# A change to a kernel

A Trainium2 kernel in raw Bass. Each change is traced through the code before it is run; then its result is given, and at the end why.

## The inputs

From the reference program:

~~~python
kernel_name = 'mk_dlrm_tower_d1_rec_r8_a581c6'
~~~

The reference program's inputs, by name, type and shape:

~~~text
r_dense_features: float32 [2048, 128]
ids: int32 [2048, 26]
tbl_0: float32 [1250, 128]
tbl_1: float32 [125000, 128]
tbl_2: float32 [12500, 128]
tbl_3: float32 [1250, 128]
tbl_4: float32 [1000, 128]
tbl_5: float32 [1250, 128]
tbl_6: float32 [1250, 128]
tbl_7: float32 [12500, 128]
tbl_8: float32 [1250, 128]
tbl_9: float32 [1000, 128]
tbl_10: float32 [1250, 128]
tbl_11: float32 [1000, 128]
tbl_12: float32 [1000, 128]
tbl_13: float32 [12500, 128]
tbl_14: float32 [1000, 128]
tbl_15: float32 [1250, 128]
tbl_16: float32 [1250, 128]
tbl_17: float32 [12500, 128]
tbl_18: float32 [12500, 128]
tbl_19: float32 [1250, 128]
tbl_20: float32 [1000, 128]
tbl_21: float32 [1000, 128]
tbl_22: float32 [1250, 128]
tbl_23: float32 [12500, 128]
tbl_24: float32 [12500, 128]
tbl_25: float32 [1000, 128]
W_top1: float32 [607, 512]
b_top1: float32 [512]
W_top2: float32 [512, 256]
b_top2: float32 [256]
W_top3: float32 [256, 1]
~~~

## The kernel

This version passes the check below.

~~~python
from contextlib import ExitStack
import concourse.bass as bass
from concourse import mybir
BATCH, DIM = 2048, 128
ROWS = (1250, 125000, 12500, 1250, 1000, 1250, 1250, 12500, 1250, 1000, 1250, 1000, 1000, 12500, 1000, 1250,
        1250, 12500, 12500, 1250, 1000, 1000, 1250, 12500, 12500, 1000)
FIELDS = len(ROWS)
SHORT, LONG = 1000, 1250
LONGS = [f for f in range(FIELDS) if ROWS[f] == LONG][:1]
ONE_HOT = [f for f in range(FIELDS) if ROWS[f] == SHORT] + LONGS
GATHERED = [f for f in range(FIELDS) if f not in ONE_HOT]
PART_ROWS = 125
EVEN_ROWS = PART_ROWS // 16 * 16
VECTORS = FIELDS + 1
DENSE = VECTORS - 1
PAIRS = VECTORS * (VECTORS - 1) // 2
DELTAS = VECTORS // 2
TILE = 128
TILES = 2
CHUNK = TILES * TILE
CHUNKS = BATCH // CHUNK
ALL_TILES = CHUNKS * TILES
LAST = CHUNKS - 1
BANK = 512
QUADS = 4
STRIP = 32
PRODUCT_ROWS = STRIP * (QUADS - 1) + VECTORS
COUPLE = 2
WIDE = COUPLE * VECTORS
COUPLE_ROWS = COUPLE * STRIP
CHUNK_GROUPS = CHUNK // QUADS
STEP_GROUPS = 8
TILE_STEPS = TILE // QUADS // STEP_GROUPS
CHUNK_STEPS = TILES * TILE_STEPS
BATCH_SIZES = (4, 4, 3, 3, 3)
TILE_ROWS = len(GATHERED)
TILE_BATCHES = len(BATCH_SIZES)
assert sum(BATCH_SIZES) == TILE_ROWS
CHUNK_BATCHES = TILES * TILE_BATCHES
RING = TILES * TILE_ROWS
TILE_SLOTS = 3
PAIR = BANK // CHUNK
HOT = len(ONE_HOT)
HOT_PAIRS = -(-HOT // PAIR)
WIDTHS = [min(PAIR, HOT - PAIR * j) for j in range(HOT_PAIRS)]
PARTS = [ROWS[ONE_HOT[PAIR * j]] // PART_ROWS for j in range(HOT_PAIRS)]
FIRST_PART = [sum(WIDTHS[n] * PARTS[n] for n in range(j)) for j in range(HOT_PAIRS + 1)]
FIRST_MASK = [sum(PARTS[:j]) for j in range(HOT_PAIRS + 1)]
MASKS = FIRST_MASK[-1]
COPIED_PARTS = 2 * BANK // DIM
MASK_RING = 8
ID_RING = 5
BANKS = 4
assert CHUNK_STEPS == 2 * BANKS and STEP_GROUPS * WIDE <= BANK
KINDS = [ROWS[SHORT_] // PART_ROWS for SHORT_ in (ONE_HOT[0], ONE_HOT[-1])]
HIDDEN1, HIDDEN2 = 512, 256
PAIR_TILES = 3
PAIR_ROWS = PAIRS // PAIR_TILES
KTILES = PAIR_TILES + 1
MTILES1, MTILES2 = HIDDEN1 // 128, HIDDEN2 // 128
HALVES = 2
HALF = CHUNK // HALVES
HALF_GROUPS = CHUNK_GROUPS // HALVES
Y_ROWS = STRIP + 1
WRAP = VECTORS + DELTAS - 1
SLOT = QUADS * CHUNK_GROUPS
SLOTS = VECTORS * WRAP + (VECTORS + 1) * (VECTORS - 1) + 1
FIRST_SLOT = VECTORS * (WRAP - DELTAS)
QUAD_DMAS = 2
SCRATCH_DMAS = QUAD_DMAS * QUADS
def tile_batch(b):
    first = sum(BATCH_SIZES[:b])
    return range(first, first + BATCH_SIZES[b])
def batch_of_row(g):
    tile, v = divmod(g, TILE_ROWS)
    return tile * TILE_BATCHES + max(b for b in range(TILE_BATCHES) if tile_batch(b)[0] <= v)
def part_of(h, k):
    j, m = divmod(h, PAIR)
    return FIRST_PART[j] + m * PARTS[j] + k
def build(nc, dense, ids, ids_of_field, tables, w1, b1, w2, b2, w3, out):
    fp32, fp32r, int32 = mybir.dt.float32, mybir.dt.float32r, mybir.dt.int32
    ALU, ACT = mybir.AluOpType, mybir.ActivationFunctionType
    scratch = [nc.dram_tensor(f"scratch{n}", (SLOTS, QUADS, CHUNK_GROUPS), fp32, kind="Internal").ap()
               for n in range(2)]
    with ExitStack() as ctx:
        def sb(name, shape, dt=fp32):
            return ctx.enter_context(nc.sbuf_tensor(name, shape, dt))
        def ps(name, shape):
            return ctx.enter_context(nc.psum_tensor(name, shape, fp32))
        def sem(name):
            return ctx.enter_context(nc.semaphore(name))
        identity = sb("identity", [128, 128])
        row_of_int = sb("row_of_int", [128, sum(KINDS)], int32)
        ids_sb = sb("ids_sb", [TILE, ALL_TILES, FIELDS], int32)
        hot_ids = sb("hot_ids", [128, ID_RING, PAIR * CHUNK], int32)
        masks = sb("masks", [PART_ROWS, MASK_RING, PAIR * CHUNK], fp32r)
        high = sb("high", [PART_ROWS, FIRST_PART[-1], DIM], fp32r)
        low = sb("low", [PART_ROWS, FIRST_PART[-1], DIM], fp32r)
        rows = sb("rows", [TILE, RING, DIM])
        vectors = sb("vectors", [DIM, TILE_SLOTS * TILE, STRIP])
        products = sb("products", [128, WIDE, CHUNK_GROUPS])
        dense_sb = sb("dense_sb", [DIM, 2, CHUNK])
        features = sb("features", [128, KTILES, CHUNK])
        w1_sb = sb("w1_sb", [128, KTILES, HIDDEN1])
        w2_sb = sb("w2_sb", [128, MTILES1, HIDDEN2])
        w3_sb = sb("w3_sb", [128, MTILES2])
        b1_sb = sb("b1_sb", [128, MTILES1])
        b2_sb = sb("b2_sb", [128, MTILES2])
        hidden1 = sb("hidden1", [128, MTILES1, CHUNK])
        hidden2 = sb("hidden2", [128, MTILES2, CHUNK])
        w1_again = hidden2[:, :, :].rearrange("p m n -> p (m n)")
        spare = ((vectors[:, 2 * TILE:3 * TILE, :].rearrange("p s v -> p (s v)"), (0, 1, 8)),
                 (products[:, :, :].rearrange("p x g -> p (x g)"), (2,)),
                 (w2_sb[:, :, :].rearrange("p k n -> p (k n)"), (3,)),
                 (w1_sb[:, :, :].rearrange("p k n -> p (k n)"), (4, 5)),
                 (features[:, :, :].rearrange("p k n -> p (k n)"), (6,)),
                 (hidden1[:, :, :].rearrange("p k n -> p (k n)"), (7,)))
        def stage(h):
            for place, hs in spare:
                if h in hs:
                    at = sum(PARTS[before // PAIR] for before in hs[:hs.index(h)]) * DIM
                    return place[:, at:at + PARTS[h // PAIR] * DIM].rearrange("p (k d) -> p k d", d=DIM)
        moved = ps("moved", [128, BANK])
        banks = ps("banks", [128, BANKS, BANK])
        mlp = ps("mlp", [128, 2, BANK])
        copied = mlp[:, :, :].rearrange("p a b -> p (a b)").rearrange("p (k d) -> p k d", d=DIM)
        row_of = ps("row_of", [128, BANK])
        ids_loaded = [sem(f"ids_loaded{n}") for n in range(2)]
        hot_ids_loaded = [sem(f"hot_ids_loaded{n}") for n in range(ID_RING)]
        dense_loaded = [sem(f"dense_loaded{n}") for n in range(2)]
        table_loaded = [sem(f"table_loaded{n}") for n in range(HOT)]
        weights_loaded = sem("weights_loaded")
        constants_made = sem("constants_made")
        pads_cleared = sem("pads_cleared")
        rows_loaded = [sem(f"rows_loaded{b}") for b in range(CHUNK_BATCHES)]
        rows_numbered = sem("rows_numbered")
        high_made = sem("high_made")
        table_copied = sem("table_copied")
        low_made = sem("low_made")
        weights_summed = sem("weights_summed")
        mask_made = sem("mask_made")
        mask_used = sem("mask_used")
        pair_kept = sem("pair_kept")
        dense_placed = sem("dense_placed")
        dense_kept = sem("dense_kept")
        batch_ready = sem("batch_ready")
        batch_kept = sem("batch_kept")
        step_ready = sem("step_ready")
        step_kept = sem("step_kept")
        scratch_written = sem("scratch_written")
        last_written = sem("last_written")
        pairs_loaded = sem("pairs_loaded")
        half_loaded = [sem(f"half_loaded{n}") for n in range(HALVES)]
        first_ready = sem("first_ready")
        first_kept = sem("first_kept")
        second_ready = sem("second_ready")
        second_kept = sem("second_kept")
        y_ready = sem("y_ready")
        y_kept = sem("y_kept")
        out_written = sem("out_written")
        WEIGHTS = 7
        CONSTANTS = 4
        def of_tile(t):
            return t % TILE_SLOTS * TILE
        def of_chunk(c, v, count):
            first, second = of_tile(TILES * c), of_tile(TILES * c + 1)
            whole = vectors[:, first:first + 1, v:v + 1]
            return bass.AP(whole.tensor, whole.offset,
                           [list(whole.ap[0]), [1, count], [(second - first) * STRIP, TILES], [STRIP, TILE]])
        def write_quad(engine, c, q, written, half=None):
            groups = slice(0, CHUNK_GROUPS) if half is None else groups_of(half)
            own = VECTORS * (COUPLE - 1 - q % COUPLE)
            at = q * CHUNK_GROUPS if half is None else half * HALF + q * HALF_GROUPS
            for rows_, columns, slot in (
                ((0, VECTORS - 1), (0, VECTORS - 1), VECTORS * (WRAP - VECTORS + 1)),
                ((DELTAS + 1, VECTORS), (VECTORS - DELTAS, VECTORS), (VECTORS + 1) * (DELTAS + 1)),
            ):
                height, width = rows_[1] - rows_[0], columns[1] - columns[0]
                into = bass.AP(scratch[c % 2].tensor, slot * SLOT + at,
                               [[(VECTORS + 1) * SLOT, height], [VECTORS * SLOT, width],
                                [1, groups.stop - groups.start]])
                engine.dma_start(into, products[STRIP * q + rows_[0]:STRIP * q + rows_[1],
                                                 own + columns[0]:own + columns[1], groups])\
                    .then_inc(written, 16)
        def groups_of(half):
            return slice(half * HALF_GROUPS, (half + 1) * HALF_GROUPS)
        def samples_of(half):
            return slice(half * HALF, (half + 1) * HALF)
        block = ctx.enter_context(nc.Block())
        @block.sync
        def _(sp):
            def load_ids(n, tiles):
                sp.dma_start(ids_sb[:, tiles, :],
                             ids[tiles.start * TILE:tiles.stop * TILE, :].rearrange("(t p) f -> p t f", p=TILE))\
                    .then_inc(ids_loaded[n], 16)
            def load_table(h):
                table, parts = tables[ONE_HOT[h]], PARTS[h // PAIR]
                for p in (slice(0, EVEN_ROWS), slice(EVEN_ROWS, PART_ROWS)):
                    sp.dma_start(stage(h)[p, :, :],
                                 table[p.start * parts:p.stop * parts, :].rearrange("(p k) d -> p k d", k=parts))\
                        .then_inc(table_loaded[h], 16)
            def load_hot_ids(c, j):
                n = c * HOT_PAIRS + j
                if c >= CHUNKS:
                    return
                if n >= ID_RING:
                    c_, j_ = divmod(n - ID_RING, HOT_PAIRS)
                    sp.wait_ge(mask_made, c_ * MASKS + FIRST_MASK[j_ + 1])
                first, size = j * PAIR * CHUNK, WIDTHS[j] * CHUNK
                sp.dma_start(hot_ids[:, n % ID_RING, 0:size],
                             ids_of_field[c:c + 1, first:first + size].broadcast_to([128, size])).then_inc(hot_ids_loaded[n % ID_RING], 16)
            def load_dense(c):
                if c >= CHUNKS:
                    return
                if c >= 2:
                    sp.wait_ge(dense_kept, c - 1)
                sp.dma_start(dense_sb[:, c % 2, :], dense[c * DIM:(c + 1) * DIM, :]).then_inc(dense_loaded[c % 2], 16)
            def write_products(c):
                sp.wait_ge(step_kept, (c + 1) * CHUNK_STEPS)
                if c >= 2:
                    sp.wait_ge(pairs_loaded, 16 * (c - 1))
                for q in range(QUADS):
                    write_quad(sp, c, q, scratch_written)
            def load_pairs(c):
                sp.wait_ge(scratch_written, 16 * SCRATCH_DMAS * (c + 1))
                if c:
                    sp.wait_ge(first_ready, MTILES1 * c)
                sp.dma_start(features[0:PAIR_ROWS, 0:PAIR_TILES, :],
                             scratch[c % 2][FIRST_SLOT:FIRST_SLOT + PAIRS, :, :]
                             .rearrange("(k p) q g -> p k (q g)", p=PAIR_ROWS)).then_inc(pairs_loaded, 16)
            def store_y(c):
                if c < 0:
                    return
                sp.wait_ge(y_kept, c + 1)
                for half in range(HALVES):
                    first = c * CHUNK + half * HALF
                    sp.dma_start(out[first:first + HALF, :].rearrange("b o -> o b"),
                                 hidden2[half * STRIP:half * STRIP + 1, 1, 0:HALF]).then_inc(out_written, 16)
            def write_last(half):
                sp.wait_ge(step_kept, LAST * CHUNK_STEPS + (half + 1) * TILE_STEPS)
                if half == 0:
                    sp.wait_ge(pairs_loaded, 16 * (LAST - 1))
                for q in range(QUADS if half == 0 else QUADS // 2):
                    write_quad(sp, LAST, q, scratch_written, half)
            def load_last(half):
                if half:
                    sp.wait_ge(scratch_written, 16 * (SCRATCH_DMAS * (LAST + 2) - QUADS // 2 * QUAD_DMAS))
                    sp.wait_ge(last_written, 16 * QUADS // 2 * QUAD_DMAS)
                else:
                    sp.wait_ge(scratch_written, 16 * SCRATCH_DMAS * (LAST + 1))
                    sp.wait_ge(first_ready, MTILES1 * LAST)
                sp.dma_start(features[0:PAIR_ROWS, 0:PAIR_TILES, samples_of(half)],
                             scratch[LAST % 2][FIRST_SLOT:FIRST_SLOT + PAIRS, :, :]
                             .rearrange("(k p) q g -> p k (q g)", p=PAIR_ROWS)[:, :, samples_of(half)])\
                    .then_inc(half_loaded[half], 16)
            def store_last(half):
                first = LAST * CHUNK + half * HALF
                sp.wait_ge(y_kept, LAST + half + 1)
                sp.dma_start(out[first:first + HALF, :].rearrange("b o -> o b"),
                             hidden2[0:1, 1, samples_of(half)]).then_inc(out_written, 16)
            load_ids(0, slice(0, TILES))
            load_hot_ids(0, 0)
            load_table(0)
            load_table(1)
            load_table(2)
            load_hot_ids(0, 1)
            load_table(3)
            load_table(4)
            load_hot_ids(0, 2)
            load_table(5)
            load_table(6)
            load_hot_ids(0, 3)
            load_table(7)
            load_table(8)
            load_hot_ids(0, 4)
            load_dense(0)
            load_ids(1, slice(TILES, ALL_TILES))
            for j in range(HOT_PAIRS):
                load_hot_ids(1, j)
            load_dense(1)
            sp.wait_ge(low_made, HOT)
            sp.wait_ge(mask_used, MASKS + 1)
            for into, source in (
                (w1_sb[0:PAIR_ROWS, 0:PAIR_TILES, :], w1[0:PAIRS, :].rearrange("(k p) n -> p k n", p=PAIR_ROWS)),
                (w1_sb[:, PAIR_TILES, :], w1[PAIRS:PAIRS + DIM, :]),
                (w1_again, w1[PAIRS + DIM:PAIRS + 2 * DIM, :]),
                (w2_sb[:, :, :], w2.rearrange("(k p) n -> p k n", p=128)),
                (w3_sb[:, :], w3),
                (b1_sb[:, :], b1),
                (b2_sb[:, :], b2),
            ):
                sp.dma_start(into, source).then_inc(weights_loaded, 16)
            def chunk(i):
                write_products(i - 1)
                load_pairs(i - 1)
                load_hot_ids(i + 1, 0)
                load_hot_ids(i + 1, 1)
                load_dense(i + 1)
                store_y(i - 2)
                load_hot_ids(i + 1, 2)
                load_hot_ids(i + 1, 3)
                load_hot_ids(i + 1, 4)
            for i in range(1, CHUNKS):
                chunk(i)
            write_last(0)
            load_last(0)
            store_y(LAST - 1)
            write_last(1)
            load_last(1)
            store_last(0)
            store_last(1)
            sp.wait_ge(out_written, 16 * HALVES * CHUNKS)
        @block.gpsimd
        def _(pool):
            nc.gpsimd.memset(identity[:, :], 0.0).then_inc(constants_made, 1)
            for n, parts in enumerate(KINDS):
                first = sum(KINDS[:n])
                nc.gpsimd.iota(row_of_int[:, first:first + parts], pattern=[[1, parts]], base=0,
                               channel_multiplier=parts)\
                    .then_inc(constants_made, 1)
            pool.wait_ge(constants_made, CONSTANTS - 1)
            nc.gpsimd.affine_select(out=identity[:, :], in_=identity[:, :], compare_op=ALU.not_equal, fill=1.0,
                                    base=0, pattern=[[-1, 128]], channel_multiplier=1).then_inc(constants_made, 1)
            def gather(tile, b):
                last = tile * TILE_ROWS + tile_batch(b)[-1]
                if last >= RING:
                    pool.wait_ge(batch_ready, batch_of_row(last - RING) + 1)
                for v in tile_batch(b):
                    f = GATHERED[v]
                    pool.indirect_dma_start(
                        rows[:, (tile * TILE_ROWS + v) % RING, :], None, tables[f][:, :],
                        bass.IndirectOffsetOnAxis(ap=ids_sb[:, tile, f:f + 1], axis=0),
                    ).then_inc(rows_loaded[tile % TILES * TILE_BATCHES + b], 16)
            for tile in range(ALL_TILES):
                if tile == 0:
                    pool.wait_ge(ids_loaded[0], 16)
                if tile == TILES:
                    pool.wait_ge(ids_loaded[1], 16)
                for b in range(TILE_BATCHES):
                    gather(tile, b)
        @block.tensor
        def _(pe):
            def turn(t, b):
                if t >= ALL_TILES:
                    return
                n = t * TILE_BATCHES + b
                batch = tile_batch(b)
                pe.wait_ge(rows_loaded[t % TILES * TILE_BATCHES + b], (t // TILES + 1) * 16 * len(batch))
                if n:
                    pe.wait_ge(batch_kept, n)
                for m, v in enumerate(batch):
                    last = nc.tensor.transpose(moved[:, m * TILE:(m + 1) * TILE],
                                               rows[:, (t * TILE_ROWS + v) % RING, :], identity[:, :])
                last.then_inc(batch_ready, 1)
            def look_up(c, j):
                if c == 0:
                    pe.wait_ge(low_made, PAIR * j + WIDTHS[j])
                elif j < BANKS:
                    pe.wait_ge(step_kept, c * CHUNK_STEPS - BANKS + j + 1)
                if j >= BANKS:
                    pe.wait_ge(pair_kept, c * HOT_PAIRS + j - BANKS + 1)
                for k in range(PARTS[j]):
                    mask = c * MASKS + FIRST_MASK[j] + k
                    pe.wait_ge(mask_made, mask + 1)
                    for m in range(WIDTHS[j]):
                        for part in (high, low):
                            last = nc.tensor.matmul(banks[:, j % BANKS, m * CHUNK:(m + 1) * CHUNK], part[:, part_of(j * PAIR + m, k), :],
                                                    masks[:, mask % MASK_RING, m * CHUNK:(m + 1) * CHUNK],
                                                    start=(part is high and m == 0 and k == 0),
                                                    stop=(part is low and m == WIDTHS[j] - 1 and k == PARTS[j] - 1))
                    last.then_inc(mask_used, 1)
            def multiply(c, s):
                if s == 0:
                    pe.wait_ge(batch_kept, c * CHUNK_BATCHES + TILE_BATCHES)
                    pe.wait_ge(pair_kept, (c + 1) * HOT_PAIRS)
                    pe.wait_ge(dense_placed, c + 1)
                    pe.wait_ge(pads_cleared, min(c + 1, 2))
                if s == TILE_STEPS:
                    pe.wait_ge(batch_kept, (c + 1) * CHUNK_BATCHES)
                if s >= BANKS:
                    pe.wait_ge(step_kept, c * CHUNK_STEPS + s - BANKS + 1)
                t, of_step = divmod(s, TILE_STEPS)
                for g in range(STEP_GROUPS):
                    at = of_tile(c * TILES + t) + (of_step * STEP_GROUPS + g) * QUADS
                    for q in range(0, QUADS, COUPLE):
                        to = q * STRIP
                        last = nc.tensor.matmul(banks[to:to + COUPLE_ROWS, s % BANKS, g * WIDE:(g + 1) * WIDE],
                                                vectors[:, at + q:at + q + COUPLE, :],
                                                vectors[:, at + q:at + q + COUPLE, 0:VECTORS],
                                                start=True, stop=True, tile_position=(0, to))
                last.then_inc(step_ready, 1)
            def first_layer(c, m):
                if c < 0:
                    return
                if m == 0:
                    pe.wait_ge(pairs_loaded, 16 * (c + 1))
                    pe.wait_ge(dense_kept, c + 1)
                    if c == 0:
                        pe.wait_ge(weights_summed, 1)
                    else:
                        pe.wait_ge(second_kept, MTILES2 * c)
                        pe.wait_ge(y_kept, c)
                if m >= 2:
                    pe.wait_ge(first_kept, MTILES1 * c + m - 1)
                for k in range(KTILES):
                    height = PAIR_ROWS if k < PAIR_TILES else DIM
                    last = nc.tensor.matmul(mlp[:, m % 2, 0:CHUNK], w1_sb[0:height, k, m * 128:(m + 1) * 128],
                                            features[0:height, k, :], start=(k == 0), stop=(k == KTILES - 1))
                last.then_inc(first_ready, 1)
            def second_layer(c, m):
                if c < 0:
                    return
                if m == 0:
                    pe.wait_ge(first_kept, MTILES1 * (c + 1))
                for k in range(MTILES1):
                    last = nc.tensor.matmul(mlp[:, m, 0:CHUNK], w2_sb[:, k, m * 128:(m + 1) * 128], hidden1[:, k, :],
                                            start=(k == 0), stop=(k == MTILES1 - 1))
                last.then_inc(second_ready, 1)
            def last_layer(c):
                if c < 0:
                    return
                for m in range(MTILES2):
                    pe.wait_ge(second_kept, MTILES2 * c + m + 1)
                    for half in range(HALVES):
                        to = half * STRIP
                        last = nc.tensor.matmul(mlp[to:to + 1, 0, 0:HALF], w3_sb[:, m:m + 1],
                                                hidden2[:, m, :].rearrange("d (q g) -> d q g", q=QUADS)[:, :, groups_of(half)],
                                                start=(m == 0), stop=(m == MTILES2 - 1),
                                                tile_position=(0, to))
                last.then_inc(y_ready, 1)
            def first_of_half(half, m):
                firsts, seconds = MTILES1 * (LAST + half), MTILES2 * (LAST + half)
                if m == 0:
                    pe.wait_ge(half_loaded[half], 16)
                    if half == 0:
                        pe.wait_ge(dense_kept, CHUNKS)
                        pe.wait_ge(second_kept, seconds)
                        pe.wait_ge(y_kept, LAST)
                if m >= 2:
                    pe.wait_ge(first_kept, firsts + m - 1)
                for k in range(KTILES):
                    height = PAIR_ROWS if k < PAIR_TILES else DIM
                    last = nc.tensor.matmul(mlp[:, m % 2, 0:HALF], w1_sb[0:height, k, m * 128:(m + 1) * 128],
                                            features[0:height, k, samples_of(half)],
                                            start=(k == 0), stop=(k == KTILES - 1))
                last.then_inc(first_ready, 1)
            def rest_of_half(half):
                firsts, seconds = MTILES1 * (LAST + half), MTILES2 * (LAST + half)
                pe.wait_ge(step_kept, CHUNKS * CHUNK_STEPS)
                if half:
                    pe.wait_ge(second_kept, seconds)
                for k in range(MTILES1):
                    pe.wait_ge(first_kept, firsts + k + 1)
                    for m in range(MTILES2):
                        last = nc.tensor.matmul(banks[:, m, 0:HALF], w2_sb[:, k, m * 128:(m + 1) * 128],
                                                hidden1[:, k, samples_of(half)],
                                                start=(k == 0), stop=(k == MTILES1 - 1))
                        if k == MTILES1 - 1:
                            last.then_inc(second_ready, 1)
                if half:
                    pe.wait_ge(y_kept, LAST + half)
                for m in range(MTILES2):
                    pe.wait_ge(second_kept, seconds + m + 1)
                    last = nc.tensor.matmul(banks[0:1, MTILES2, 0:HALF], w3_sb[:, m:m + 1],
                                            hidden2[:, m, samples_of(half)],
                                            start=(m == 0), stop=(m == MTILES2 - 1))
                last.then_inc(y_ready, 1)
            def end():
                second_layer(LAST - 1, 1)
                last_layer(LAST - 1)
                turn(ALL_TILES - 1, TILE_BATCHES - 1)
                first_of_half(0, 0)
                multiply(LAST, 4)
                multiply(LAST, 5)
                first_of_half(0, 1)
                first_of_half(0, 2)
                multiply(LAST, 6)
                multiply(LAST, 7)
                first_of_half(0, 3)
                rest_of_half(0)
                for m in range(MTILES1):
                    first_of_half(1, m)
                rest_of_half(1)
            def first_chunk():
                look_up(0, 0)
                turn(0, 0)
                look_up(0, 1)
                turn(0, 1)
                look_up(0, 2)
                turn(0, 2)
                turn(0, 3)
                look_up(0, 3)
                turn(0, 4)
                turn(1, 0)
                look_up(0, 4)
                turn(1, 1)
                multiply(0, 0)
                multiply(0, 1)
                turn(1, 2)
                multiply(0, 2)
                multiply(0, 3)
                turn(1, 3)
                turn(1, 4)
                multiply(0, 4)
                multiply(0, 5)
                multiply(0, 6)
                multiply(0, 7)
                look_up(1, 0)
            def second_chunk():
                turn(2, 0)
                look_up(1, 1)
                turn(2, 1)
                look_up(1, 2)
                turn(2, 2)
                look_up(1, 3)
                turn(2, 3)
                look_up(1, 4)
                turn(2, 4)
                end_of_chunk(1)
            def chunk(i):
                a = TILES * i
                turn(a, 0)
                look_up(i, 1)
                last_layer(i - 2)
                turn(a, 1)
                look_up(i, 2)
                turn(a, 2)
                look_up(i, 3)
                turn(a, 3)
                look_up(i, 4)
                turn(a, 4)
                end_of_chunk(i)
            def end_of_chunk(i):
                b = TILES * i + 1
                first_layer(i - 1, 0)
                multiply(i, 0)
                multiply(i, 1)
                turn(b, 0)
                first_layer(i - 1, 1)
                multiply(i, 2)
                multiply(i, 3)
                turn(b, 1)
                first_layer(i - 1, 2)
                turn(b, 2)
                first_layer(i - 1, 3)
                turn(b, 3)
                second_layer(i - 1, 0)
                if i < LAST:
                    turn(b, 4)
                    second_layer(i - 1, 1)
                    multiply(i, 4)
                    multiply(i, 5)
                    multiply(i, 6)
                    multiply(i, 7)
                    look_up(i + 1, 0)
            pe.wait_ge(constants_made, CONSTANTS)
            first_chunk()
            second_chunk()
            for i in range(2, CHUNKS):
                chunk(i)
            end()
        @block.vector
        def _(dve):
            def split(h):
                dve.wait_ge(high_made, h + 1)
                dve.wait_ge(table_copied, h + 1)
                for first, last, whole in ((0, COPIED_PARTS, copied), (COPIED_PARTS, PARTS[h // PAIR], stage(h))):
                    if first < last:
                        p = slice(part_of(h, first), part_of(h, last))
                        done = nc.vector.tensor_tensor(low[:, p, :], whole[0:PART_ROWS, first:last, :],
                                                       high[:, p, :].bitcast(fp32), ALU.subtract)
                done.then_inc(low_made, 1)
            def make_masks(c, j, ks=None):
                n = c * HOT_PAIRS + j
                dve.wait_ge(hot_ids_loaded[n % ID_RING], 16 * (n // ID_RING + 1))
                for k in ks or range(PARTS[j]):
                    mask = c * MASKS + FIRST_MASK[j] + k
                    if mask >= MASK_RING:
                        dve.wait_ge(mask_used, mask + 1 - MASK_RING)
                    row = sum(KINDS[:KINDS.index(PARTS[j])]) + k
                    size = WIDTHS[j] * CHUNK
                    nc.vector.tensor_tensor(masks[:, mask % MASK_RING, 0:size],
                                            hot_ids[0:PART_ROWS, n % ID_RING, 0:size],
                                            row_of[0:PART_ROWS, row:row + 1].broadcast_to([PART_ROWS, size]),
                                            ALU.is_equal).then_inc(mask_made, 1)
            def place_dense(c):
                if c >= 1:
                    dve.wait_ge(step_ready, (TILES * c - 1) * TILE_STEPS)
                dve.wait_ge(dense_loaded[c % 2], 16 * (c // 2 + 1))
                nc.vector.tensor_copy(of_chunk(c, DENSE, 1),
                                      dense_sb[:, c % 2, :].rearrange("d (v t s) -> d v t s", v=1, t=TILES))\
                    .then_inc(dense_placed, 1)
            def keep_step(c, s):
                first = s * STEP_GROUPS
                dve.wait_ge(step_ready, c * CHUNK_STEPS + s + 1)
                nc.vector.tensor_copy(
                    products[0:PRODUCT_ROWS, ::-1, first:first + STEP_GROUPS].rearrange("p x g -> p g x"),
                    banks[0:PRODUCT_ROWS, s % BANKS, 0:STEP_GROUPS * WIDE]
                    .rearrange("p (g x) -> p g x", g=STEP_GROUPS)).then_inc(step_kept, 1)
            def first_of_half(m):
                if m == 0:
                    dve.wait_ge(second_ready, MTILES2 * LAST)
                dve.wait_ge(first_ready, MTILES1 * LAST + m + 1)
                nc.vector.tensor_scalar(hidden1[:, m, samples_of(0)], mlp[:, m % 2, 0:HALF], b1_sb[:, m:m + 1], 0.0,
                                        ALU.add, ALU.max).then_inc(first_kept, 1)
            def end():
                first_of_half(0)
                keep_step(LAST, 5)
                first_of_half(1)
                first_of_half(2)
                keep_step(LAST, 7)
                first_of_half(3)
                dve.wait_ge(out_written, 16 * HALVES * LAST)
                for m in range(MTILES2):
                    dve.wait_ge(second_ready, MTILES2 * LAST + m + 1)
                    nc.vector.tensor_scalar(hidden2[:, m, samples_of(0)], banks[:, m, 0:HALF], b2_sb[:, m:m + 1], 0.0,
                                            ALU.add, ALU.max).then_inc(second_kept, 1)
                dve.wait_ge(y_ready, LAST + 1)
                nc.vector.tensor_copy(
                    hidden2[0:1, 1, samples_of(0)].rearrange("o (g q) -> o q g", q=QUADS),
                    banks[0:1, MTILES2, 0:HALF].rearrange("o (q g) -> o q g", q=QUADS)).then_inc(y_kept, 1)
            def keep_dense(c):
                if c:
                    dve.wait_ge(first_ready, MTILES1 * c)
                else:
                    dve.wait_ge(low_made, HOT)
                dve.wait_ge(dense_loaded[c % 2], 16 * (c // 2 + 1))
                halves = 1 if c < LAST else HALVES
                nc.vector.tensor_copy(features[:, PAIR_TILES, :].rearrange("d (h q g) -> d h q g", h=halves, q=QUADS),
                                      dense_sb[:, c % 2, :].rearrange("d (h g q) -> d h q g", h=halves, q=QUADS))\
                    .then_inc(dense_kept, 1)
            def clear_pads(first, last):
                nc.vector.memset(vectors[:, of_tile(first):of_tile(last) + TILE, VECTORS:STRIP], 0.0).then_inc(pads_cleared, 1)
            clear_pads(0, 1)
            dve.wait_ge(constants_made, CONSTANTS)
            nc.vector.tensor_copy(row_of[:, 0:sum(KINDS)], row_of_int[:, :]).then_inc(rows_numbered, 1)
            dve.wait_ge(rows_numbered, 1)
            make_masks(0, 0)
            split(0)
            split(1)
            split(2)
            for j in range(1, HOT_PAIRS - 1):
                make_masks(0, j, range(0, 4))
                split(PAIR * j + 1)
                make_masks(0, j, range(4, PARTS[j]))
                split(PAIR * j + 2)
            make_masks(0, HOT_PAIRS - 1)
            place_dense(0)
            clear_pads(2, 2)
            def sum_weights():
                dve.wait_ge(weights_loaded, 16 * WEIGHTS)
                nc.vector.tensor_tensor(w1_sb[:, PAIR_TILES, :], w1_sb[:, PAIR_TILES, :], w1_again[:, :],
                                        ALU.add).then_inc(weights_summed, 1)
            for i in range(1, CHUNKS):
                make_masks(i, 0)
                place_dense(i)
                make_masks(i, 1)
                keep_dense(i - 1)
                for j in range(2, HOT_PAIRS):
                    if i == 1 and j == HOT_PAIRS - 1:
                        sum_weights()
                    make_masks(i, j)
            keep_dense(CHUNKS - 1)
            end()
        @block.scalar
        def _(act):
            def round_table(h):
                act.wait_ge(table_loaded[h], 32)
                p = slice(part_of(h, 0), part_of(h, PARTS[h // PAIR]))
                nc.scalar.activation(high[:, p, :], stage(h)[0:PART_ROWS, :, :], ACT.Copy).then_inc(high_made, 1)
            def copy_table(h):
                act.wait_ge(table_loaded[h], 32)
                if h:
                    act.wait_ge(low_made, h)
                nc.scalar.activation(copied[0:PART_ROWS, :, :], stage(h)[0:PART_ROWS, 0:COPIED_PARTS, :], ACT.Copy)\
                    .then_inc(table_copied, 1)
            def keep_pair(c, j):
                if j == 0 and c >= 1:
                    act.wait_ge(step_ready, (TILES * c - 1) * TILE_STEPS)
                act.wait_ge(mask_used, c * MASKS + FIRST_MASK[j + 1])
                nc.scalar.activation(of_chunk(c, TILE_ROWS + j * PAIR, WIDTHS[j]),
                                     banks[:, j % BANKS, 0:WIDTHS[j] * CHUNK]
                                     .rearrange("d (v t s) -> d v t s", v=WIDTHS[j], t=TILES), ACT.Copy)\
                    .then_inc(pair_kept, 1)
            def keep_batch(t, b):
                if t >= ALL_TILES:
                    return
                n = t * TILE_BATCHES + b
                batch = tile_batch(b)
                at = of_tile(t)
                if b == 0 and t == TILE_SLOTS - 1:
                    act.wait_ge(low_made, HOT)
                if b == 0 and t >= TILE_SLOTS:
                    act.wait_ge(step_ready, (t - TILE_SLOTS + 1) * TILE_STEPS)
                act.wait_ge(batch_ready, n + 1)
                nc.scalar.activation(
                    vectors[:, at:at + TILE, batch[0]:batch[-1] + 1].rearrange("d s v -> d v s"),
                    moved[:, 0:len(batch) * TILE].rearrange("d (v s) -> d v s", s=TILE), ACT.Copy)\
                    .then_inc(batch_kept, 1)
            def keep_step(c, s):
                n = c * CHUNK_STEPS + s
                first = s * STEP_GROUPS
                if n == 0:
                    act.wait_ge(low_made, HOT)
                if s == 0 and c:
                    act.wait_ge(scratch_written, 16 * SCRATCH_DMAS * c)
                act.wait_ge(step_ready, n + 1)
                nc.scalar.activation(
                    products[0:PRODUCT_ROWS, ::-1, first:first + STEP_GROUPS].rearrange("p x g -> p g x"),
                    banks[0:PRODUCT_ROWS, s % BANKS, 0:STEP_GROUPS * WIDE]
                    .rearrange("p (g x) -> p g x", g=STEP_GROUPS),
                    ACT.Copy).then_inc(step_kept, 1)
            def keep_first(c, m):
                if c < 0:
                    return
                if m == 0 and c:
                    act.wait_ge(second_ready, MTILES2 * c)
                if m == 0 and c == 0:
                    act.wait_ge(weights_loaded, 16 * WEIGHTS)
                act.wait_ge(first_ready, MTILES1 * c + m + 1)
                nc.scalar.activation(hidden1[:, m, :], mlp[:, m % 2, 0:CHUNK], ACT.Relu, bias=b1_sb[:, m:m + 1])\
                    .then_inc(first_kept, 1)
            def keep_second(c, m):
                if c < 0:
                    return
                if m == 0:
                    if c == 0:
                        act.wait_ge(weights_summed, 1)
                    else:
                        act.wait_ge(out_written, 16 * HALVES * c)
                act.wait_ge(second_ready, MTILES2 * c + m + 1)
                nc.scalar.activation(hidden2[:, m, :], mlp[:, m, 0:CHUNK], ACT.Relu, bias=b2_sb[:, m:m + 1])\
                    .then_inc(second_kept, 1)
            def keep_y(c):
                if c < 0:
                    return
                act.wait_ge(y_ready, c + 1)
                nc.scalar.activation(
                    hidden2[0:Y_ROWS, 1, 0:HALF].rearrange("o (g q) -> o q g", q=QUADS),
                    mlp[0:Y_ROWS, 0, 0:HALF].rearrange("o (q g) -> o q g", q=QUADS), ACT.Copy).then_inc(y_kept, 1)
            def keep_last():
                firsts, seconds = MTILES1 * (LAST + 1), MTILES2 * (LAST + 1)
                samples = samples_of(1)
                for m in range(MTILES1):
                    act.wait_ge(first_ready, firsts + m + 1)
                    nc.scalar.activation(hidden1[:, m, samples], mlp[:, m % 2, 0:HALF], ACT.Relu,
                                         bias=b1_sb[:, m:m + 1]).then_inc(first_kept, 1)
                for m in range(MTILES2):
                    act.wait_ge(second_ready, seconds + m + 1)
                    nc.scalar.activation(hidden2[:, m, samples], banks[:, m, 0:HALF], ACT.Relu,
                                         bias=b2_sb[:, m:m + 1]).then_inc(second_kept, 1)
                act.wait_ge(y_ready, LAST + 2)
                nc.scalar.activation(
                    hidden2[0:1, 1, samples].rearrange("o (g q) -> o q g", q=QUADS),
                    banks[0:1, MTILES2, 0:HALF].rearrange("o (q g) -> o q g", q=QUADS), ACT.Copy).then_inc(y_kept, 1)
            def first_chunk():
                copy_table(0)
                round_table(0)
                round_table(1)
                copy_table(1)
                round_table(2)
                copy_table(2)
                round_table(3)
                copy_table(3)
                round_table(4)
                copy_table(4)
                keep_pair(0, 0)
                keep_batch(0, 0)
                round_table(5)
                copy_table(5)
                keep_pair(0, 1)
                keep_batch(0, 1)
                round_table(6)
                copy_table(6)
                round_table(7)
                copy_table(7)
                keep_pair(0, 2)
                keep_batch(0, 2)
                round_table(8)
                copy_table(8)
                keep_batch(0, 3)
                keep_pair(0, 3)
                keep_batch(0, 4)
                keep_batch(1, 0)
                keep_pair(0, 4)
                keep_batch(1, 1)
                keep_step(0, 0)
                keep_step(0, 1)
                keep_batch(1, 2)
                keep_step(0, 2)
                keep_step(0, 3)
                keep_batch(1, 3)
                keep_batch(1, 4)
                keep_step(0, 4)
                keep_step(0, 5)
                keep_step(0, 6)
                keep_step(0, 7)
                keep_pair(1, 0)
            def second_chunk():
                keep_batch(2, 0)
                keep_pair(1, 1)
                keep_batch(2, 1)
                keep_pair(1, 2)
                keep_batch(2, 2)
                keep_pair(1, 3)
                keep_batch(2, 3)
                keep_pair(1, 4)
                keep_batch(2, 4)
                end_of_chunk(1)
            def chunk(i):
                a = TILES * i
                keep_batch(a, 0)
                keep_pair(i, 1)
                keep_y(i - 2)
                keep_batch(a, 1)
                keep_pair(i, 2)
                keep_batch(a, 2)
                keep_pair(i, 3)
                keep_batch(a, 3)
                keep_pair(i, 4)
                keep_batch(a, 4)
                end_of_chunk(i)
            def end_of_chunk(i):
                b = TILES * i + 1
                keep_first(i - 1, 0)
                keep_step(i, 0)
                keep_step(i, 1)
                keep_batch(b, 0)
                keep_first(i - 1, 1)
                keep_step(i, 2)
                keep_step(i, 3)
                keep_batch(b, 1)
                keep_first(i - 1, 2)
                keep_batch(b, 2)
                keep_first(i - 1, 3)
                keep_batch(b, 3)
                keep_second(i - 1, 0)
                if i < LAST:
                    keep_batch(b, 4)
                    keep_second(i - 1, 1)
                    keep_step(i, 4)
                    keep_step(i, 5)
                    keep_step(i, 6)
                    keep_step(i, 7)
                    keep_pair(i + 1, 0)
            first_chunk()
            second_chunk()
            for i in range(2, CHUNKS):
                chunk(i)
            keep_second(LAST - 1, 1)
            keep_y(LAST - 1)
            keep_batch(ALL_TILES - 1, TILE_BATCHES - 1)
            keep_step(LAST, 4)
            keep_step(LAST, 6)
            act.wait_ge(step_kept, CHUNKS * CHUNK_STEPS)
            for q in range(QUADS // 2, QUADS):
                write_quad(act, LAST, q, last_written, 1)
            keep_last()
def _w1_order():
    at = {}
    for a in range(VECTORS):
        for b in range(a + 1, VECTORS):
            at[a, b] = DIM + len(at)
    reference = [f + 1 for f in GATHERED + ONE_HOT] + [0]
    order = []
    for delta in range(DELTAS, 0, -1):
        for i in range(VECTORS):
            a, b = reference[i], reference[(i + delta) % VECTORS]
            order.append(at[min(a, b), max(a, b)])
    return order + list(range(DIM)) + list(range(DIM + PAIRS, DIM + PAIRS + DIM))
def kernel(**inputs):
    import numpy as _np
    import concourse.bacc as _bacc
    from concourse import mybir as _mybir
    from concourse.bass_utils import run_bass_kernel_spmd as _run
    nc = _bacc.Bacc("TRN2", target_bir_lowering=False, num_devices=1)
    arrays = {}
    def declare(name, a):
        arrays[f"in_{name}_dram"] = _np.ascontiguousarray(a)
        return nc.dram_tensor(f"in_{name}_dram", a.shape, _mybir.dt.from_np(a.dtype), kind="ExternalInput").ap()
    def chunk_by_chunk(a):
        return a.reshape(CHUNKS, CHUNK, -1).transpose(0, 2, 1)
    dense = declare("dense", chunk_by_chunk(_np.asarray(inputs["r_dense_features"])).reshape(CHUNKS * DIM, CHUNK))
    ids = declare("ids", inputs["ids"])
    ids_of_field = declare("ids_of_field",
                           chunk_by_chunk(_np.asarray(inputs["ids"])[:, ONE_HOT]).reshape(CHUNKS, -1))
    tables = [declare(f"tbl_{f}", inputs[f"tbl_{f}"]) for f in range(FIELDS)]
    w1 = declare("w1", _np.asarray(inputs["W_top1"])[_w1_order()])
    def columns(name):
        return declare(name, _np.asarray(inputs[name]).reshape(-1, 128).T)
    rest = [columns("b_top1"), declare("W_top2", inputs["W_top2"]), columns("b_top2"), columns("W_top3")]
    out = nc.dram_tensor("out_0_dram", (BATCH, 1), _mybir.dt.float32, kind="ExternalOutput").ap()
    build(nc, dense, ids, ids_of_field, tables, w1, *rest, out)
    r = _run(nc, [arrays], core_ids=[0])
    return r.results[0]["out_0_dram"]
~~~

## The check

Each version is built for the chip and then run in the instruction-level simulator with its race detector on. The run must end, and the outputs must be finite and agree with the reference within bounds. A version can fail by a data race, a semaphore race, a deadlock, NaN or inf, wrong values, a read of memory that it has not written, or a refusal by the build. The simulator fills memory that was never written with NaN and refuses most reads of bytes that still belong to an earlier tile.

## Change 1, to the kernel above

~~~diff
--- before.py
+++ after.py
@@ -32,7 +32,8 @@
 STEP_GROUPS = 8
 TILE_STEPS = TILE // QUADS // STEP_GROUPS
 CHUNK_STEPS = TILES * TILE_STEPS
-BATCH_SIZES = (4, 4, 3, 3, 3)
+ALL_KEPT = CHUNKS * CHUNK_STEPS + 1
+BATCH_SIZES = (4, 4, 4, 4, 1)
 TILE_ROWS = len(GATHERED)
 TILE_BATCHES = len(BATCH_SIZES)
 assert sum(BATCH_SIZES) == TILE_ROWS
@@ -66,7 +67,7 @@
 SLOT = QUADS * CHUNK_GROUPS
 SLOTS = VECTORS * WRAP + (VECTORS + 1) * (VECTORS - 1) + 1
 FIRST_SLOT = VECTORS * (WRAP - DELTAS)
-QUAD_DMAS = 2
+QUAD_DMAS = 3
 SCRATCH_DMAS = QUAD_DMAS * QUADS
 def tile_batch(b):
     first = sum(BATCH_SIZES[:b])
@@ -172,7 +173,8 @@
             own = VECTORS * (COUPLE - 1 - q % COUPLE)
             at = q * CHUNK_GROUPS if half is None else half * HALF + q * HALF_GROUPS
             for rows_, columns, slot in (
-                ((0, VECTORS - 1), (0, VECTORS - 1), VECTORS * (WRAP - VECTORS + 1)),
+                ((0, DELTAS), (1, VECTORS - 1), VECTORS * (WRAP - VECTORS + 2)),
+                ((DELTAS, VECTORS - 1), (0, DELTAS), VECTORS * (WRAP - VECTORS + 1) + (VECTORS + 1) * DELTAS),
                 ((DELTAS + 1, VECTORS), (VECTORS - DELTAS, VECTORS), (VECTORS + 1) * (DELTAS + 1)),
             ):
                 height, width = rows_[1] - rows_[0], columns[1] - columns[0]
@@ -237,7 +239,7 @@
                     sp.dma_start(out[first:first + HALF, :].rearrange("b o -> o b"),
                                  hidden2[half * STRIP:half * STRIP + 1, 1, 0:HALF]).then_inc(out_written, 16)
             def write_last(half):
-                sp.wait_ge(step_kept, LAST * CHUNK_STEPS + (half + 1) * TILE_STEPS)
+                sp.wait_ge(step_kept, ALL_KEPT if half else LAST * CHUNK_STEPS + TILE_STEPS)
                 if half == 0:
                     sp.wait_ge(pairs_loaded, 16 * (LAST - 1))
                 for q in range(QUADS if half == 0 else QUADS // 2):
@@ -446,7 +448,7 @@
                 last.then_inc(first_ready, 1)
             def rest_of_half(half):
                 firsts, seconds = MTILES1 * (LAST + half), MTILES2 * (LAST + half)
-                pe.wait_ge(step_kept, CHUNKS * CHUNK_STEPS)
+                pe.wait_ge(step_kept, ALL_KEPT)
                 if half:
                     pe.wait_ge(second_kept, seconds)
                 for k in range(MTILES1):
@@ -460,7 +462,7 @@
                 if half:
                     pe.wait_ge(y_kept, LAST + half)
                 for m in range(MTILES2):
-                    pe.wait_ge(second_kept, seconds + m + 1)
+                    pe.wait_ge(second_kept, seconds + (MTILES2 if half else m + 1))
                     last = nc.tensor.matmul(banks[0:1, MTILES2, 0:HALF], w3_sb[:, m:m + 1],
                                             hidden2[:, m, samples_of(half)],
                                             start=(m == 0), stop=(m == MTILES2 - 1))
@@ -469,14 +471,10 @@
                 second_layer(LAST - 1, 1)
                 last_layer(LAST - 1)
                 turn(ALL_TILES - 1, TILE_BATCHES - 1)
-                first_of_half(0, 0)
-                multiply(LAST, 4)
-                multiply(LAST, 5)
-                first_of_half(0, 1)
-                first_of_half(0, 2)
-                multiply(LAST, 6)
-                multiply(LAST, 7)
-                first_of_half(0, 3)
+                for s in range(TILE_STEPS, CHUNK_STEPS):
+                    multiply(LAST, s)
+                for m in range(MTILES1):
+                    first_of_half(0, m)
                 rest_of_half(0)
                 for m in range(MTILES1):
                     first_of_half(1, m)
@@ -590,13 +588,13 @@
                 nc.vector.tensor_copy(of_chunk(c, DENSE, 1),
                                       dense_sb[:, c % 2, :].rearrange("d (v t s) -> d v t s", v=1, t=TILES))\
                     .then_inc(dense_placed, 1)
-            def keep_step(c, s):
+            def keep_step(c, s, of=slice(0, STEP_GROUPS)):
                 first = s * STEP_GROUPS
                 dve.wait_ge(step_ready, c * CHUNK_STEPS + s + 1)
                 nc.vector.tensor_copy(
-                    products[0:PRODUCT_ROWS, ::-1, first:first + STEP_GROUPS].rearrange("p x g -> p g x"),
-                    banks[0:PRODUCT_ROWS, s % BANKS, 0:STEP_GROUPS * WIDE]
-                    .rearrange("p (g x) -> p g x", g=STEP_GROUPS)).then_inc(step_kept, 1)
+                    products[0:PRODUCT_ROWS, ::-1, first + of.start:first + of.stop].rearrange("p x g -> p g x"),
+                    banks[0:PRODUCT_ROWS, s % BANKS, of.start * WIDE:of.stop * WIDE]
+                    .rearrange("p (g x) -> p g x", x=WIDE)).then_inc(step_kept, 1)
             def first_of_half(m):
                 if m == 0:
                     dve.wait_ge(second_ready, MTILES2 * LAST)
@@ -604,12 +602,10 @@
                 nc.vector.tensor_scalar(hidden1[:, m, samples_of(0)], mlp[:, m % 2, 0:HALF], b1_sb[:, m:m + 1], 0.0,
                                         ALU.add, ALU.max).then_inc(first_kept, 1)
             def end():
-                first_of_half(0)
                 keep_step(LAST, 5)
-                first_of_half(1)
-                first_of_half(2)
-                keep_step(LAST, 7)
-                first_of_half(3)
+                keep_step(LAST, 7, slice(0, STEP_GROUPS // 2))
+                for m in range(MTILES1):
+                    first_of_half(m)
                 dve.wait_ge(out_written, 16 * HALVES * LAST)
                 for m in range(MTILES2):
                     dve.wait_ge(second_ready, MTILES2 * LAST + m + 1)
@@ -619,6 +615,10 @@
                 nc.vector.tensor_copy(
                     hidden2[0:1, 1, samples_of(0)].rearrange("o (g q) -> o q g", q=QUADS),
                     banks[0:1, MTILES2, 0:HALF].rearrange("o (q g) -> o q g", q=QUADS)).then_inc(y_kept, 1)
+                m = MTILES2 - 1
+                dve.wait_ge(second_ready, MTILES2 * (LAST + 1) + m + 1)
+                nc.vector.tensor_scalar(hidden2[:, m, samples_of(1)], banks[:, m, 0:HALF], b2_sb[:, m:m + 1], 0.0,
+                                        ALU.add, ALU.max).then_inc(second_kept, 1)
             def keep_dense(c):
                 if c:
                     dve.wait_ge(first_ready, MTILES1 * c)
@@ -697,7 +697,7 @@
                     vectors[:, at:at + TILE, batch[0]:batch[-1] + 1].rearrange("d s v -> d v s"),
                     moved[:, 0:len(batch) * TILE].rearrange("d (v s) -> d v s", s=TILE), ACT.Copy)\
                     .then_inc(batch_kept, 1)
-            def keep_step(c, s):
+            def keep_step(c, s, of=slice(0, STEP_GROUPS)):
                 n = c * CHUNK_STEPS + s
                 first = s * STEP_GROUPS
                 if n == 0:
@@ -706,9 +706,9 @@
                     act.wait_ge(scratch_written, 16 * SCRATCH_DMAS * c)
                 act.wait_ge(step_ready, n + 1)
                 nc.scalar.activation(
-                    products[0:PRODUCT_ROWS, ::-1, first:first + STEP_GROUPS].rearrange("p x g -> p g x"),
-                    banks[0:PRODUCT_ROWS, s % BANKS, 0:STEP_GROUPS * WIDE]
-                    .rearrange("p (g x) -> p g x", g=STEP_GROUPS),
+                    products[0:PRODUCT_ROWS, ::-1, first + of.start:first + of.stop].rearrange("p x g -> p g x"),
+                    banks[0:PRODUCT_ROWS, s % BANKS, of.start * WIDE:of.stop * WIDE]
+                    .rearrange("p (g x) -> p g x", x=WIDE),
                     ACT.Copy).then_inc(step_kept, 1)
             def keep_first(c, m):
                 if c < 0:
@@ -745,7 +745,7 @@
                     act.wait_ge(first_ready, firsts + m + 1)
                     nc.scalar.activation(hidden1[:, m, samples], mlp[:, m % 2, 0:HALF], ACT.Relu,
                                          bias=b1_sb[:, m:m + 1]).then_inc(first_kept, 1)
-                for m in range(MTILES2):
+                for m in range(MTILES2 - 1):
                     act.wait_ge(second_ready, seconds + m + 1)
                     nc.scalar.activation(hidden2[:, m, samples], banks[:, m, 0:HALF], ACT.Relu,
                                          bias=b2_sb[:, m:m + 1]).then_inc(second_kept, 1)
@@ -852,7 +852,8 @@
             keep_batch(ALL_TILES - 1, TILE_BATCHES - 1)
             keep_step(LAST, 4)
             keep_step(LAST, 6)
-            act.wait_ge(step_kept, CHUNKS * CHUNK_STEPS)
+            keep_step(LAST, 7, slice(STEP_GROUPS // 2, STEP_GROUPS))
+            act.wait_ge(step_kept, ALL_KEPT)
             for q in range(QUADS // 2, QUADS):
                 write_quad(act, LAST, q, last_written, 1)
             keep_last()
~~~

### Trace

1. The hunks, in order.
   - `ALL_KEPT` = 8*8+1 = 65. `BATCH_SIZES` becomes (4,4,4,4,1), which touches `moved`, `rows` and `rows_loaded`.
   - `QUAD_DMAS` = 3, so `SCRATCH_DMAS` = 12. `write_quad` cuts its first rectangle in two (`products`, `scratch`).
   - `write_last(1)` and `rest_of_half` wait for 65 on `step_kept`. The last-layer wait on `second_kept` becomes both-at-once for half 1.
   - PE `end` issues multiplies 4..7 before `first_of_half(0, m)`.
   - Both `keep_step` functions take a group range. Vector `end` keeps step 5, then step 7 groups 0..3. Scalar keeps 4, 6, then step 7 groups 4..7.
   - Vector takes the half-1 `hidden2` m=1 piece; scalar `keep_last` keeps only m=0.

2. Batches. Eight fields have 1000 rows and one 1250-row field joins them, so HOT = 9 and `TILE_ROWS` = 17 = 4+4+4+4+1. The widest batch fills 4*128 = 512 columns of `moved`, exactly one bank. For tile 2, batch 4: last = 2*17+16 = 50, 50-34 = 16, `batch_of_row(16)` = 4, and the gather waits for `batch_ready` 5. The PE waits for `(t // TILES + 1) * 16 * len(batch)`, for t=15, b=4: 8*16*1 = 128. The gathers give eight increments of 16. The five-batch loops remain five, so no call is missing.

3. Does the cut rectangle leave a read slot unwritten? The old formula is slot = 351+28r+27c. The new first piece starts at 27*14 = 378 for c=1, the same formula, with r 0..12 and c 1..25. The second starts at 351+28*13 = 715 for r=13, c=0, with r 13..25 and c 0..12. The read covers slots 702..1052, where d=1..13 needs c = 26-r-d. At r=0 that is 13..25; at r=12, 1..13; at r=13, 0..12; at r=25, only 0. All are inside. The wrapped pairs remain with the third piece, 28r+27c-378, r 14..26.

4. Can two of these DMAs write one slot? Within the first two pieces equality needs a row difference of 27, and rows differ by at most 25. Against the third, 729 = 28*dr+27*dc needs dr=0, dc=27 or dr=27, dc=-1, neither possible. The largest slot is 351+336+675 = 1362 < 1782. The DMAs are disjoint and in bounds.

5. Scratch counts. A full chunk adds 12 DMAs. `load_last(0)` wants 16*96: seven chunks give 84 and `write_last(0)` gives 12. `load_last(1)` wants 16*(108-6) = 16*102, and the two sync quads add 6. `last_written` wants 16*4//2*3 = 96, and scalar issues 2*3 DMAs of 16. Each count matches. The reuse wait `pairs_loaded` 16*(c-1) still stands before the scratch writes.

6. `step_kept` in the last chunk. Steps 0..3 reach 60. Then scalar adds 4, 6, 7b and vector adds 5, 7a, giving 65. Could step 5's increment fill the 60 that `write_last(0)` uses? The PE reaches multiply 4 only after `turn(15, 4)`, which waits `batch_kept` 79; scalar issues `keep_step(7, 3)` before `keep_batch(15, 1)`, and its FIFO with completion increments puts 60 first. Multiplies 4..7 wait for 57, 58, 59, 60, so all four can proceed.

7. Does the moved PE block hang? `first_of_half(0, 0)` waits `half_loaded[0]`, whose load needs scratch 16*96 and `first_ready` 28, both available earlier. Vector keeps 5 and 7a with `step_ready` 62 and 64, which multiplies supply without needing `first_kept`. Then m=0..3 alternate `mlp` banks with the waits `first_kept` 28+m-1. Sync reaches `write_last(1)` after `y_kept` 7, already supplied by scalar's `keep_y(6)`. No cycle is found.

8. The half-1 second layer. The PE posts `second_ready` 17 and 18. Scalar reads bank 0 at 17, vector bank 1 at 18, so these are separate banks. Either engine may supply the first `second_kept` increment, but the PE waits 16+2 = 18 before both matmuls, so identity does not matter. Scalar's later `hidden2[0:1, 1, 128:256]` write waits `y_ready` 9, after the PE's read and vector's write. Vector's `out_written` 224 protects the older stores.

9. The split step 7. Vector executes `keep_step(LAST, 7, slice(0, 4))` after `step_ready` 64; scalar executes the slice(4, 8) version after the same 64. Source bank is `s % BANKS` = 3 for both. Vector reads partitions 0..122, columns 0..215; scalar reads the same partitions, columns 216..431. Destinations in `products` are groups 56..59 and 60..63, disjoint, and `(g x)` with x=54 gives four groups properly.

10. Does any line keep the two reads apart? Scalar does `keep_step(LAST, 6)` first, vector `keep_step(LAST, 5)` first. Neither waits for the other's `step_kept`; the first common wait is 65, after both reads. Both earlier reads can be finished or nearly so when step 7 is posted. The Trainium skill's PSUM page says any two different engines on one bank × 32-partition quadrant collide, reads against reads and disjoint columns included, with wrong data for the readers. Here all four quadrants of bank 3 are shared. The former code gave whole steps to each engine: banks 0 and 2 to scalar, 1 and 3 to vector.

11. The bytes are only read, so a byte-level detector would see no conflict; a bank-level one would. The Trainium skill does not say which the simulator applies to two reads. The check does count a PSUM bank conflict as a race.

12. Weighing. Scratch coverage, the counts 65, 96 and 102, the `second_kept` handoff and the PE order all hold. The one exposed place is bank 3 read by vector and scalar at once, released by the same `step_ready` 64 with no wait between. The forecast is a PSUM bank conflict reported as a data race, with a real possibility that two reads are tolerated and the version passes.

Verdict before the run: it fails with a data race (chance of passing: 45 in 100).

### Result

The version failed with a data race.

~~~text
PsumBankConflict: PSUM bank conflict (core 0): Activation READ(banks) and the earlier DVE READ(banks) both use PSUM bank 4, partitions 0-31, and nothing orders them: the earlier instruction is DVE instruction #368 and engine Activation is only synchronized with DVE instructions through #365.
Prior Instruction I-5456 : DVE TensorCopy wait:S[step_ready]>=64 out=[dt.float32@products_set+3448:[[3456, 123], [1, 4], [-64, 54]]] in=[dt.float32@banks_set+1536:[[2048, 123], [1, 216]]]  update:S[step_kept]++1
Current Instruction I-6027 : ACT Activation wait:S[step_ready]>=64 out=[dt.float32@products_set+3452:[[3456, 123], [1, 4], [-64, 54]]] in=[dt.float32@banks_set+1752:[[2048, 123], [1, 216]], 0, 1, 0] func=ActivationFunctionType.Copy  update:S[step_kept]++1
Prior Instruction Traceback:
  File
~~~

## Trying a fix

Step 10 found it: PSUM bank 4 is `banks` index 3, offset 1536 (DVE) and 1752 (Activation), both released by `step_ready` 64. Scalar's half needs vector's completion; `step_kept` 64 counts steps 4, 5, 6 and 7a, everything except 7b itself.

~~~diff
--- before.py
+++ after.py
@@ -853,4 +853,5 @@
             keep_step(LAST, 4)
             keep_step(LAST, 6)
+            act.wait_ge(step_kept, ALL_KEPT - 1)
             keep_step(LAST, 7, slice(STEP_GROUPS // 2, STEP_GROUPS))
             act.wait_ge(step_kept, ALL_KEPT)
~~~

Before 7b, only steps 4, 5, 6 and 7a can raise `step_kept` from 60 to 64, so the wait proves vector's read of bank 3 complete. Vector's steps 5 and 7a need nothing from 7b, so no cycle arises, and 65 remains the final count. The two reads of step 7 now run in turn. The remaining risk is a second fault in the tail, such as the half-1 `second_kept` handoff, though its banks and waits recount cleanly. Chance of passing: 88 in 100.

The patched version passed the check.

The pass confirms that the conflict is gone: scalar's half of step 7 now starts after vector's half is complete, and the total stays 65. The patched version was not run on a chip. The two halves of step 7 no longer overlap. Splitting the copy by 32-partition quadrants, not by groups, is another place to mend, untried.

## Why change 1 failed

The Trainium skill's PSUM page decides it: two different engines may not use one bank × quadrant at once, read against read and disjoint columns included. Before the change vector kept step 7 whole, so in steps 4 to 7 of the last chunk scalar read indices 0 and 2 of `banks` and vector 1 and 3.

A chip is exposed as well: the page measured this pairing raising `PSUM_COLLISION`, and colliding readers mostly getting wrong data. This kernel on a chip: not run.

The trace in hindsight. The forecast of a failure was right. Steps 9 and 10 decided it.

Step 4 is false in "The largest slot is 351+336+675 = 1362". The second piece reaches 351+700+324 = 1375, still below 1782, so its conclusion stands.

Step 10 is false in "the first common wait is 65". The vector engine never waits on `step_kept`; the 65 is waited for by the scalar, tensor and sync streams. Its finding is unchanged.

The result settles the doubt of steps 11 and 12: between two different engines in PSUM the detector goes by bank and partitions, and it does not tolerate two unordered reads in columns that do not meet. The pass of the patched version supports steps 2 to 8, whose changes it keeps together, the count of 65 included.

To carry over. When two different engines use PSUM, as when one tile's evacuation is split between the vector and scalar engines, check the bank and quadrants of both accesses, not only their columns; if they share a quadrant of one bank and nothing else orders them, a wait must.
